# A change to a kernel

A Trainium2 kernel in Tile for eight cores. Each change is traced through the code before it is run; then its result is given, and at the end why.

## The inputs

From the reference program:

~~~python
kernel_name = 'mk_cond_resid_d1_seqx_r2_324d77'
_drawn_inputs = setup_float32
def setup_float32(seed: int=0):
    np.random.seed(seed)
    _w = jnp.asarray
    def _rec_inputs():
        import jax
        import jax.numpy as jnp
        _rk = jax.random.key(0)
        x = 7.22e-05 + 1 * jax.random.normal(jax.random.fold_in(_rk, 1), (16, 512, 1024), jnp.float32)
        _lenS = 512 - jax.random.randint(jax.random.fold_in(_rk, 7), (16,), 0, max(1, 512 // 4) + 1, jnp.int32)
        _lenS2 = 512 - jax.random.randint(jax.random.fold_in(_rk, 8), (16,), 0, max(1, 512 // 4) + 1, jnp.int32)
        cond_2048 = jax.random.bernoulli(jax.random.fold_in(_rk, 11), 0.5063, (16, 1024)).astype(jnp.float32)
        return (x, cond_2048)
    x, cond_2048 = _rec_inputs()
    def _L0_cond_setup():
        import jax, jax.numpy as jnp
        import numpy as np
        NH = 8
        NEG = -1e+30
        key = jax.random.key(0)
        k1, k2, k3, k4 = jax.random.split(key, 4)
        B, D, T = (4, 512, 1024)
        x = jax.random.normal(k1, (B, D, T), dtype=jnp.float32)
        mask = jax.random.randint(k2, (B, T), 0, 2).astype(jnp.float32)
        lim = float(np.sqrt(6.0 / (D + D)))
        Wq = jax.random.uniform(k3, (D, D), dtype=jnp.float32, minval=-lim, maxval=lim)
        Wo = jax.random.uniform(k4, (D, D), dtype=jnp.float32, minval=-lim, maxval=lim)
        return {'x': x, 'mask': mask, 'Wq': Wq, 'Wo': Wo}
    _L0_cond_all = _L0_cond_setup()
    _L0_cond_in = {k: v for k, v in _L0_cond_all.items() if k in ('Wq', 'Wo')}
    del _L0_cond_all
    return {'x': x, 'cond_2048': cond_2048, 'L0_cond_Wq': _L0_cond_in['Wq'], 'L0_cond_Wo': _L0_cond_in['Wo']}
def setup_float32(seed=0):
    import zlib
    import numpy as np
    out = dict(_drawn_inputs(seed))
    spreads = {}
    factors = {}
    for name, (base, spread) in spreads.items():
        noise = np.random.default_rng([zlib.crc32(name.encode()), seed]).standard_normal(out[name].shape)
        drawn = base * np.exp(spread * noise) if base else spread * noise
        out[name] = jnp.asarray(drawn.astype(out[name].dtype))
    for name, factor in factors.items():
        out[name] = (out[name] * factor).astype(out[name].dtype)
    return out
def setup_inputs():
    return {k: jnp.asarray(v).astype(jnp.bfloat16) for k, v in setup_float32(0).items()}
~~~

## The kernel

This version passes the check below.

~~~python
import numpy as np
from concourse import mybir
from concourse.libnrt import get_dma_mask_from_physical, logical_to_physical_core_id
BF = mybir.dt.bfloat16
F16 = mybir.dt.float16
F32 = mybir.dt.float32
I32 = mybir.dt.int32
U16 = mybir.dt.uint16
U32 = mybir.dt.uint32
AF = mybir.ActivationFunctionType
ALU = mybir.AluOpType
AX = mybir.AxisListType
ET = mybir.EngineType
NB = 2
H = 8
DK = 64
D = 512
T = 1024
NS = 576
NSG = 641
MCOL = NSG
UCOL = 0
SCALE = 0.125
QC = [(0, 128), (128, 192), (320, 256)]
TC = [(0, 192), (192, 336), (528, 496)]
TG = [192, 336, 498]
NSW = 128
def input_shard_spec():
    return {
        "x": (("core_a", "core_b", "hbm"), None, None),
        "cond_2048": (("core_a", "core_b", "hbm"), None),
    }
def _consts():
    p = np.arange(128)
    cols = {}
    parts = []
    at = 0
    def put(name, a):
        nonlocal at
        a = np.asarray(a, dtype=np.float32)
        cols[name] = (at, at + a.shape[1])
        parts.append(a)
        at += a.shape[1]
    put("ident", np.eye(128))
    put("upper", (p[:, None] < p[None, :]))
    put("half", np.stack([np.broadcast_to(((p % 16) // 8 == h)[None, :], (128, 128)) for h in range(2)], 1).reshape(128, 256))
    put("sel", np.stack([(p[:, None] == 2 * np.arange(64)[None, :] + h) for h in range(2)], 1).reshape(128, 128))
    put("iota16", np.broadcast_to(np.arange(16)[None], (128, 16)))
    ic = np.concatenate([np.arange(36), np.arange(32, 36), [0]])
    put("iotac", np.broadcast_to(ic[None], (128, 41)))
    put("tval", p[:, None] * 8 + np.arange(8)[None])
    put("slot", np.stack([p, 128 + p, 256 + p, 384 + p, 512 + p % 64], 1))
    return np.concatenate(parts, 1).astype(np.float16), cols
def kernel(tc, ins, outs):
    nc = tc.nc
    out = outs[0]
    x_in, m_in, wq_in, wo_in = ins["x"], ins["cond_2048"], ins["L0_cond_Wq"], ins["L0_cond_Wo"]
    carr, cc_cols = _consts()
    ctab = nc.inline_tensor(carr)
    from contextlib import ExitStack
    es = ExitStack()
    with es:
        recvp = es.enter_context(tc.sbuf_pool(name="recv", bufs=1))
        cp = es.enter_context(tc.sbuf_pool(name="const", bufs=1))
        wp = es.enter_context(tc.sbuf_pool(name="work", bufs=1))
        xp = es.enter_context(tc.sbuf_pool(name="xi", bufs=4))
        bp = es.enter_context(tc.sbuf_pool(name="batch", bufs=2))
        pp = es.enter_context(tc.sbuf_pool(name="probs", bufs=4))
        ps_s = es.enter_context(tc.psum_pool(name="ps_s", bufs=2))
        ps_v = es.enter_context(tc.psum_pool(name="ps_v", bufs=2))
        ps_m = es.enter_context(tc.psum_pool(name="ps_m", bufs=2))
        NCH = NB * 6
        recv = [recvp.tile([128, 7, 2 * TC[k // 2 % 3][1]], BF, name=f"recv{k}") for k in range(NCH - 2)]
        recv += recv[4:6]
        mk = cp.tile([128, NB, 8], BF, name="mk")
        ct = cp.tile([128, carr.shape[1]], F16, name="ct")
        xs = [wp.tile([128, 4, T], BF, name=f"x{b}") for b in range(NB)]
        wq = xp.tile([128, 4, D], BF, name="wq", tag="xi")
        wo = xp.tile([128, 4, D], BF, name="wo", tag="xi")
        with tc.manual_schedule(engines={ET.SP}):
            nc.sync.dma_start(out=mk[:], in_=m_in.rearrange("b (p j) -> p b j", j=8))
            nc.sync.dma_start(out=ct[:], in_=ctab[:, :])
            for pr in range(2):
                nc.sync.dma_start(out=xs[0][:, 2 * pr:2 * pr + 2], in_=x_in[0, 256 * pr:256 * (pr + 1), :].rearrange("(a p) t -> p a t", p=128))
            nc.sync.dma_start(out=wq[:], in_=wq_in.rearrange("(a p) i -> p a i", p=128))
            nc.sync.dma_start(out=wo[:], in_=wo_in.rearrange("(a p) i -> p a i", p=128))
            nc.sync.dma_start(out=xs[1][:], in_=x_in[1].rearrange("(a p) t -> p a t", p=128))
        def cst(name, lo=0, hi=None):
            a, b = cc_cols[name]
            return ct[:, a + lo:(b if hi is None else a + hi)]
        junk = cp.tile([128, 128], BF, name="junk")
        nc.vector.memset(junk[:].bitcast(U32), 0)
        one8 = cp.tile([128, 8], F32, name="one8")
        nc.vector.memset(one8[:], 1.0)
        onem = cp.tile([128, 128], F16, name="onem")
        nc.vector.memset(onem[:], 1.0)
        ident = cp.tile([128, 128], BF, name="ident")
        wqT = cp.tile([128, 4, D], BF, name="wqT")
        woT = cp.tile([128, 4, D], BF, name="woT")
        V = [wp.tile([128, 5, 4, 130], BF, name=f"V{b}") for b in range(NB)]
        bd = [wp.tile([128, 4, 128], BF, name=f"bd{b}") for b in range(NB)]
        qz = [[wp.tile([128, 4, NS], BF, name=f"qz{b}_{e}") for e in range(2)] for b in range(NB)]
        oc = [wp.tile([128, 2, NS + 1, 2], BF, name=f"oc{b}") for b in range(NB)]
        for b in range(NB):
            nc.gpsimd.memset(V[b][:, 4].rearrange("p a b -> p (a b)").bitcast(U32), 0)
            for e in range(2):
                nc.gpsimd.memset(qz[b][e][64 - 64 * e:128 - 64 * e].rearrange("p a b -> p (a b)").bitcast(U32), 0)
        def warm(n):
            for _ in range(n):
                wt = ps_v.tile([128, 512], F32, name="wt", tag="pv")
                nc.tensor.matmul(wt[:], lhsT=junk[:, 0:128], rhs=junk[:].unsqueeze(1).to_broadcast([128, 4, 128]), start=True, stop=True)
        cs = cp.tile([128, NB, 8], F16, name="cs")
        rowtot = cp.tile([128, NB], F16, name="rowtot")
        offs = cp.tile([128, 2, NB], F32, name="offs")
        vi = cp.tile([128, NB, 8], I32, name="vi")
        ab = cp.tile([128, 2, NB, 8], I32, name="ab")
        abf = cp.tile([128, 2, NB, 8], F16, name="abf")
        tm = cp.tile([128, NB, 8], F16, name="tm")
        gidx = [cp.tile([128, 41], U16, name=f"gidx{b}") for b in range(NB)]
        uidx = [[cp.tile([128, -(-TG[c] // 16)], U16, name=f"uidx{b}_{c}") for c in range(3)] for b in range(NB)]
        valid = cp.tile([128, NB, 5], F32, name="valid")
        vm = cp.tile([128, NB, 8], F16, name="vm")
        def number_slots():
            for b in range(NB):
                nc.vector.tensor_tensor_scan(out=cs[:, b], data0=one8[:], data1=mk[:, b], initial=0.0, op0=ALU.mult, op1=ALU.add)
            nc.vector.tensor_copy(out=rowtot[:], in_=cs[:, :, 7])
            off = ps_m.tile([128, 2, NB], F32, name="off", tag="m")
            nc.tensor.matmul(off[:, 0], lhsT=cst("upper"), rhs=rowtot[:], start=True, stop=True)
            nc.tensor.matmul(off[:, 1], lhsT=onem[:], rhs=rowtot[:], start=True, stop=True)
            nc.vector.tensor_copy(out=offs[:], in_=off[:])
            nc.vector.scalar_tensor_tensor(out=vi[:], in0=cs[:], scalar=-1.0, in1=offs[:, 0].unsqueeze(2).to_broadcast([128, NB, 8]), op0=ALU.add, op1=ALU.add)
            nc.vector.tensor_scalar(out=ab[:, 0], in0=vi[:], scalar1=4, scalar2=None, op0=ALU.arith_shift_right)
            nc.vector.tensor_scalar(out=ab[:, 1], in0=vi[:], scalar1=15, scalar2=None, op0=ALU.bitwise_and)
            nc.vector.tensor_copy(out=abf[:], in_=ab[:])
            nc.vector.tensor_tensor(out=tm[:], in0=mk[:], in1=cst("tval").unsqueeze(1).to_broadcast([128, NB, 8]), op=ALU.mult)
        def make_gather_index(b):
            bm = cp.tile([128, 8, 16], F16, name="bm")
            am = cp.tile([128, 8, 41], F16, name="am")
            bmr = cp.tile([128, 8, 8, 16], F16, name="bmr")
            nc.vector.tensor_tensor(out=bm[:], in0=cst("iota16").unsqueeze(1).to_broadcast([128, 8, 16]), in1=abf[:, 1, b].unsqueeze(2).to_broadcast([128, 8, 16]), op=ALU.is_equal)
            nc.vector.tensor_tensor(out=bm[:], in0=bm[:], in1=tm[:, b].unsqueeze(2).to_broadcast([128, 8, 16]), op=ALU.mult)
            nc.vector.tensor_copy(out=bmr[:], in_=bm[:].unsqueeze(2).to_broadcast([128, 8, 8, 16]))
            nc.vector.tensor_tensor(out=am[:], in0=cst("iotac").unsqueeze(1).to_broadcast([128, 8, 41]), in1=abf[:, 0, b].unsqueeze(2).to_broadcast([128, 8, 41]), op=ALU.is_equal)
            gp = ps_m.tile([128, 41], F32, name="gp", tag="m")
            for j in range(8):
                nc.tensor.matmul(gp[:], lhsT=bmr[:, j].rearrange("p a c -> p (a c)"), rhs=am[:, j], start=j == 0, stop=j == 7)
            nc.vector.tensor_copy(out=gidx[b][:], in_=gp[:])
        def make_output_index(b):
            um = cp.tile([128, 2, 128], F16, name="um")
            nc.vector.scalar_tensor_tensor(out=vm[:, b], in0=vi[:, b], scalar=1.0, in1=mk[:, b], op0=ALU.add, op1=ALU.mult)
            for h in range(2):
                nc.vector.tensor_tensor(out=um[:, h].rearrange("p (a j) -> p a j", j=8), in0=vm[:, b].unsqueeze(1).to_broadcast([128, 16, 8]), in1=cst("half", 128 * h, 128 * h + 128).rearrange("p (a j) -> p a j", j=8), op=ALU.mult)
            up = ps_m.tile([128, 64], F32, name="up", tag="m")
            for h in range(2):
                nc.tensor.matmul(up[:], lhsT=um[:, h], rhs=cst("sel", 64 * h, 64 * h + 64), start=h == 0, stop=h == 1)
            for c in range(3):
                w = uidx[b][c].shape[1]
                lo = TC[c][0] // 16
                top = float(QC[c][0] + QC[c][1])
                m = min(w, 64 - lo)
                if m < w:
                    nc.vector.memset(uidx[b][c][:], 0)
                nc.vector.tensor_scalar_min(out=uidx[b][c][:, 0:m], in0=up[:, lo:lo + m], scalar1=top)
        def transpose_weight(src, dst, its, acts):
            for it in its:
                tp = ps_m.tile([128, D], BF, name="tp", tag="m")
                for ot in range(4):
                    nc.tensor.transpose(tp[:, 128 * ot:128 * (ot + 1)], src[:, ot, 128 * it:128 * (it + 1)], ident[:])
                if it in acts:
                    nc.scalar.copy(out=dst[:, it], in_=tp[:])
                else:
                    nc.vector.tensor_copy(out=dst[:, it], in_=tp[:])
        xc = [None] * NB
        xsum = [cp.tile([128, 4], F32, name=f"xsum{b}") for b in range(NB)]
        xi = {}
        def interleave(b, dt, act):
            pr, e = dt // 2, dt % 2
            if e == 0:
                xi[b, pr] = xp.tile([128, T, 2], BF, name="xi", tag="xi")
            if act:
                nc.scalar.activation(out=xi[b, pr][:, :, e], in_=xs[b][:, dt], func=AF.Copy, accum_out=xsum[b][:, dt:dt + 1])
            else:
                nc.vector.tensor_scalar(out=xi[b, pr][:, :, e], in0=xs[b][:, dt], scalar1=1.0, scalar2=None, op0=ALU.mult, op1=ALU.add, accum_out=xsum[b][:, dt:dt + 1])
        def gather_x(b, pr):
            if pr == 0:
                xc[b] = bp.tile([128, 2, NSG + 1, 2], BF, name="xc", bufs=1)
            nc.gpsimd.indirect_copy(
                out=xc[b][:, pr, 0:NSG, :].bitcast(U32).rearrange("p a b -> p (a b)"),
                data=xi[b, pr][:].bitcast(U32).rearrange("p a b -> p (a b)"),
                idxs=gidx[b][:, 0:41], i_know_this_is_slow=True)
        def mark_valid(b):
            nc.vector.tensor_scalar(out=valid[:, b], in0=cst("slot"), scalar1=offs[:, 1, b:b + 1], scalar2=None, op0=ALU.is_lt)
            nc.gpsimd.tensor_copy(out=V[b][:, 0:4, :, 0:130:129], in_=valid[:, b, 0:4].unsqueeze(2).unsqueeze(3).to_broadcast([128, 4, 4, 2]))
            for e in range(2):
                r = slice(64 * e, 64 * e + 64)
                nc.gpsimd.tensor_copy(out=V[b][r, 4, :, 129 * e:129 * e + 1], in_=valid[r, b, 4:5].unsqueeze(1).to_broadcast([64, 4, 1]))
        def vproj(b, vp, st, dts):
            for dt in dts:
                nc.tensor.matmul(vp, lhsT=xc[b][:, dt // 2, 128 * st:128 * (st + 1), dt % 2], rhs=wqT[:, dt], start=dt == 0, stop=dt == 3)
        def vstore(b, vp, st, act):
            v3 = vp.rearrange("p (h d) -> p h d", h=4)
            vld = valid[:, b, st:st + 1]
            if st < 4:
                if act:
                    nc.scalar.activation(out=V[b][:, st, :, 1:129], in_=v3, func=AF.Copy, scale=vld)
                else:
                    nc.vector.tensor_scalar(out=V[b][:, st, :, 1:129], in0=v3, scalar1=vld, scalar2=None, op0=ALU.mult)
            else:
                for e in range(2):
                    r = slice(64 * e, 64 * e + 64)
                    nc.vector.tensor_scalar(out=V[b][r, st, :, 1 + 64 * e:65 + 64 * e], in0=v3[r, :, 64 * e:64 * e + 64], scalar1=vld[r], scalar2=None, op0=ALU.mult)
        def transpose_q(b, hp, act):
            tp = ps_m.tile([128, 640], BF, name="tq", tag="m")
            for st in range(5):
                nc.tensor.transpose(tp[:, 128 * st:128 * (st + 1)], V[b][:, st, hp, 1:129], ident[:])
            if act:
                nc.scalar.copy(out=qz[b][0][0:64, hp], in_=tp[0:64, 0:576])
            else:
                nc.vector.tensor_copy(out=qz[b][0][0:64, hp], in_=tp[0:64, 0:576])
            nc.vector.tensor_copy(out=qz[b][1][64:128, hp, 0:512], in_=tp[64:128, 0:512])
            nc.vector.tensor_copy(out=bd[b][:, hp], in_=tp[:, 512:640])
            nc.vector.tensor_copy(out=qz[b][1][64:128, hp, 512:576], in_=tp[64:128, 576:640])
        def uniform_rows(b):
            for pr in range(2):
                nc.vector.tensor_scalar_mul(out=xc[b][:, pr, MCOL, :], in0=xsum[b][:, 2 * pr:2 * pr + 2], scalar1=1.0 / T)
            qm = ps_m.tile([128, 8], F32, name="qm", tag="m")
            for mt in range(4):
                for dt in range(4):
                    nc.tensor.matmul(qm[:, mt:mt + 1], lhsT=wqT[:, dt, 128 * mt:128 * (mt + 1)], rhs=xc[b][:, dt // 2, MCOL, dt % 2:dt % 2 + 1], start=dt == 0, stop=dt == 3)
            qms = bp.tile([128, 4], BF, name="qms")
            nc.vector.tensor_copy(out=qms[:], in_=qm[:, 0:4])
            return qms
        def uniform_out(b, qms):
            om = ps_m.tile([128, 8], F32, name="om", tag="m")
            for mt in range(4):
                for hp in range(4):
                    nc.tensor.matmul(om[:, mt:mt + 1], lhsT=woT[:, hp, 128 * mt:128 * (mt + 1)], rhs=qms[:, hp:hp + 1], start=hp == 0, stop=hp == 3)
            nc.vector.tensor_copy(out=oc[b][:, :, UCOL, :], in_=om[:, 0:4].rearrange("p (a e) -> p a e", e=2))
        class Chunk:
            def __init__(s, b, c):
                s.b, s.c = b, c
                s.q0, s.qn = QC[c]
                s.nt = -(-s.qn // 128)
                s.w = s.qn // s.nt
                s.kpt = min(4, 512 // s.qn)
                s.P = {}
                s.ctxT = None
            def units(s):
                u = [(s, hp, k0) for hp in range(4) for k0 in range(0, 4, s.kpt)]
                u.insert(2 if (s.b, s.c) == (0, 0) else 0, (s, -1, 0))
                return u
        def fill(u):
            s, hp, k0 = u
            b, q0, qn = s.b, s.q0, s.qn
            sp = ps_s.tile([128, 2, 512], F32, name="s", tag="s")
            if hp < 0:
                for h in range(4):
                    o = sp[:, h // 2, (h % 2) * qn:(h % 2 + 1) * qn]
                    for e in range(2):
                        nc.tensor.matmul(o, lhsT=bd[b][:, h], rhs=qz[b][e][:, h, q0:q0 + qn], start=e == 0, stop=e == 1)
                P = pp.tile([128, 4, qn], BF, name="P4", bufs=2)
                nc.scalar.activation(out=P[:].rearrange("p (a b) q -> p a (b q)", a=2), in_=sp[:, :, 0:2 * qn], func=AF.Exp, scale=SCALE)
                s.P4 = P
            else:
                for kt in range(s.kpt):
                    for e in range(2):
                        nc.tensor.matmul(sp[:, e, kt * qn:(kt + 1) * qn], lhsT=qz[b][e][:, hp, 128 * (k0 + kt):128 * (k0 + kt + 1)], rhs=qz[b][e][:, hp, q0:q0 + qn], start=True, stop=True)
                P = pp.tile([128, 2, s.kpt, qn], BF, name="P", tag="P")
                nc.scalar.activation(out=P[:].rearrange("p e k q -> p e (k q)"), in_=sp[:, :, 0:s.kpt * qn], func=AF.Exp, scale=SCALE)
                s.P[hp, k0] = P
        def pv(s, hp):
            b = s.b
            o2 = ps_v.tile([128, 2, 130], F32, name="pv", tag="pv")
            s.cn = getattr(s, "cn", {})
            cn = s.cn[hp] = bp.tile([128, 2, 2, DK], BF, name="cn")
            rc = bp.tile([128, 2, 2], F32, name="rc")
            nt, w = s.nt, s.w
            for ti in range(nt):
                o = ti * w
                for e in range(2):
                    for kt in range(5):
                        src = s.P[hp, kt // s.kpt * s.kpt][:, e, kt % s.kpt, o:o + w] if kt < 4 else s.P4[:, hp, o:o + w]
                        nc.tensor.matmul(o2[0:w, ti, 65 * e:65 * e + 65], lhsT=src, rhs=V[b][:, kt, hp, 65 * e:65 * e + 65], start=kt == 0, stop=kt == 4)
            nc.vector.reciprocal(rc[0:w, 0:nt], o2[0:w, 0:nt, 0:130:129])
            nc.vector.tensor_tensor(out=cn[0:w, 0:nt], in0=o2[0:w, 0:nt, 1:129].rearrange("p t (e d) -> p t e d", e=2), in1=rc[0:w, 0:nt].unsqueeze(3).to_broadcast([w, nt, 2, DK]), op=ALU.mult)
        def tail(s, hp):
            if s.ctxT is None:
                s.ctxT = bp.tile([128, 4, s.qn], BF, name="ctxT", tag=f"ctxT")
            tp = ps_m.tile([128, s.qn], BF, name="tc", tag="m")
            w = s.w
            for ti in range(s.nt):
                nc.tensor.transpose(tp[:, ti * w:ti * w + w], s.cn[hp][0:w, ti].rearrange("p e d -> p (e d)"), ident[0:w, 0:w])
            nc.vector.tensor_copy(out=s.ctxT[:, hp], in_=tp[:])
        def wo_proj(s, pr):
            b, c, q0, qn = s.b, s.c, s.q0, s.qn
            t0, tw = TC[c]
            op = ps_m.tile([128, 2, qn], F32, name="op", tag="m")
            for e in range(2):
                for hp in range(4):
                    nc.tensor.matmul(op[:, e], lhsT=woT[:, hp, 256 * pr + 128 * e:256 * pr + 128 * e + 128], rhs=s.ctxT[:, hp], start=hp == 0, stop=hp == 3)
            nc.vector.tensor_copy(out=oc[b][:, pr, 1 + q0:1 + q0 + qn, :].rearrange("p q e -> p e q"), in_=op[:])
            g = bp.tile([128, TG[c], 2], BF, name=f"g{c}", tag="g", bufs=1)
            nc.gpsimd.indirect_copy(
                out=g[:].bitcast(U32).rearrange("p a b -> p (a b)"),
                data=oc[b][:, pr, 0:1 + q0 + qn].bitcast(U32).rearrange("p a b -> p (a b)"),
                idxs=uidx[b][c][:], i_know_this_is_slow=True)
            y = bp.tile([128, 2, tw], BF, name=f"y{c}", tag="y", bufs=3)
            nc.gpsimd.tensor_tensor(out=y[:], in0=xs[b][:, 2 * pr:2 * pr + 2, t0:t0 + tw], in1=g[:, 0:tw, :].rearrange("p t e -> p e t"), op=ALU.add)
            ship((s.b * 3 + s.c) * 2 + pr, s.b, s.c, pr, y)
        def out_view(core, b, c, pr):
            t0, tw = TC[c]
            return out[core * NB + b].rearrange("(a p) t -> p a t", p=128)[:, 2 * pr:2 * pr + 2, t0:t0 + tw]
        link = [None, None]
        links = es.enter_context(ExitStack())
        def open_link(n, ks):
            links.close()
            link[0] = links.enter_context(tc.collective(replica_groups=[list(range(8))], shared_outs=[recv[k][:] for k in ks], sems=len(ks), stream=f"s{n}"))
            link[1] = ks[0]
        def ship(k, b, c, pr, y):
            yf = y[:].rearrange("p a t -> p (a t)")
            if k == 0:
                open_link(0, range(10))
            if k == 10:
                open_link(1, range(10, 12))
            cc, sem = link[0], link[0].sems[k - link[1]]
            for arm in tc.SwitchCoreId([ET.Pool, ET.SP], n=NSW):
                me = arm.logical % 8
                root = logical_to_physical_core_id(arm.logical - me, arm.node_id_4)
                if me == 0:
                    cc.wait_entry_barrier(synchronizes=[])
                    tot = 0
                    for r in range(1, 8):
                        ph = logical_to_physical_core_id(arm.logical + r, arm.node_id_4)
                        tot += bin(get_dma_mask_from_physical(ph, root)).count("1")
                    nc.sync.dma_start(out=out_view(0, b, c, pr), in_=y[:])
                    cc.wait_inc(sem, tot, acquire=[recv[k][:]])
                    for r in range(1, 8):
                        nc.sync.dma_start(out=out_view(r, b, c, pr), in_=recv[k][:, r - 1].rearrange("p (a t) -> p a t", a=2))
                else:
                    mask = get_dma_mask_from_physical(int(arm) % 128, root)
                    cc.remote_dma(recv[k][:, me - 1], yf, remote_sem=sem, pid=root % 8, routing_id=arm.pa.rid, dma_engine_mask=mask)
        with tc.manual_schedule(engines={ET.PE, ET.DVE, ET.Activation, ET.Pool}):
            warm(6)
            number_slots()
            nc.vector.tensor_copy(out=ident[:], in_=cst("ident"))
            warm(8)
            make_gather_index(0)
            for b in range(NB):
                mark_valid(b)
            warm(5)
            for dt in range(4):
                interleave(0, dt, dt < 3)
            for pr in range(2):
                gather_x(0, pr)
            transpose_weight(wq, wqT, range(4), (1, 3))
            va = [ps_s.tile([128, 2, 512], F32, name="s", tag="s") for _ in range(2)]
            v4 = ps_m.tile([128, D], F32, name="vp", tag="m")
            vps = [va[st // 2][:, st % 2] for st in range(4)] + [v4[:]]
            for st in range(5):
                vproj(0, vps[st], st, (0, 1))
            make_gather_index(1)
            for b in range(NB):
                make_output_index(b)
            for st in range(5):
                vproj(0, vps[st], st, (2, 3))
            for st in range(5):
                vstore(0, vps[st], st, st % 2 == 0)
            chunks = [Chunk(b, c) for b in range(NB) for c in range(3)]
            units = [u for s in chunks for u in s.units()]
            qm = {}
            def vpiece(st):
                vp = ps_m.tile([128, D], F32, name="vp", tag="m")
                vproj(1, vp[:], st, range(4))
                vstore(1, vp[:], st, False)
            extra = {}
            def place(i, f):
                extra.setdefault(i, []).append(f)
            transpose_q(0, 0, True)
            fill(units[0])
            for hp in range(1, 4):
                transpose_q(0, hp, True)
            place(1, lambda: transpose_weight(wo, woT, (0, 1), ()))
            place(2, lambda: transpose_weight(wo, woT, (2, 3), ()))
            place(3, lambda: qm.update({0: uniform_rows(0)}))
            place(4, lambda: uniform_out(0, qm[0]))
            for dt in range(4):
                place(7 + dt // 2, lambda dt=dt: interleave(1, dt, dt % 2 == 0))
            place(8, lambda: gather_x(1, 0))
            place(8, lambda: gather_x(1, 1))
            for st in range(5):
                place(12 + st, lambda st=st: vpiece(st))
            for hp in range(4):
                place(17 + hp, lambda hp=hp: transpose_q(1, hp, False))
            place(20, lambda: qm.update({1: uniform_rows(1)}))
            place(21, lambda: uniform_out(1, qm[1]))
            later = {}
            done = set()
            for i, (s, hp, k0) in enumerate(units):
                if i + 1 < len(units):
                    fill(units[i + 1])
                for f in later.pop(i, []):
                    f()
                for f in extra.pop(i, []):
                    f()
                ready = [h for h in range(4) if (s, h) not in done and hasattr(s, "P4") and all((h, k) in s.P and units.index((s, h, k)) <= i for k in range(0, 4, s.kpt))]
                if units.index((s, -1, 0)) > i:
                    ready = []
                for h in ready:
                    done.add((s, h))
                    pv(s, h)
                    later.setdefault(i + 1, []).append(lambda s=s, h=h: tail(s, h))
                    if h == 3:
                        later.setdefault(i + 2, []).append(lambda s=s: wo_proj(s, 0))
                        later.setdefault(i + 2, []).append(lambda s=s: wo_proj(s, 1))
            for i in sorted(later):
                for f in later[i]:
                    f()
~~~

## The check

Each version is built for the chip and then run in the instruction-level simulator with its race detector on. The run must end, and the outputs must be finite and agree with the reference within bounds. A version can fail by a data race, a semaphore race, a deadlock, NaN or inf, wrong values, a read of memory that it has not written, or a refusal by the build. The simulator fills memory that was never written with NaN and refuses most reads of bytes that still belong to an earlier tile. Tile gives a tile its slot at its first write; tiles of one tag take their slots in the order in which the code first writes them, while other ready work may be reordered; a deadlock over slots is found when the kernel is built. The race detector takes semaphore waits and drains, with what follows from them, as order. Queue order serves between TensorE's matmuls and transposes, except in the row-tile case below; on another engine it does not order a compute instruction's write after an earlier compute instruction's read, whatever the distance. It also counts as data races, when nothing orders them, two engines on one PSUM bank and 32-partition quadrant, reads included; two matmuls from different row tiles of one tiling mode into one bank and quadrant; and two Pool instructions in which different Q7 cores both read or both write the same 16 partitions, the cores being counted from each operand's start partition. A wait on an engine's compute instruction covers its earlier compute instructions. Most reads of SBUF or PSUM bytes last written under another tensor's name are refused, padding included.

## Change 1, to the kernel above

~~~diff
--- before.py
+++ after.py
@@ -63,7 +63,7 @@
         recvp = es.enter_context(tc.sbuf_pool(name="recv", bufs=1))
         cp = es.enter_context(tc.sbuf_pool(name="const", bufs=1))
         wp = es.enter_context(tc.sbuf_pool(name="work", bufs=1))
-        xp = es.enter_context(tc.sbuf_pool(name="xi", bufs=4))
+        xp = es.enter_context(tc.sbuf_pool(name="xi", bufs=5))
         bp = es.enter_context(tc.sbuf_pool(name="batch", bufs=2))
         pp = es.enter_context(tc.sbuf_pool(name="probs", bufs=4))
         ps_s = es.enter_context(tc.psum_pool(name="ps_s", bufs=2))
@@ -82,7 +82,7 @@
             nc.sync.dma_start(out=ct[:], in_=ctab[:, :])
             for pr in range(2):
                 nc.sync.dma_start(out=xs[0][:, 2 * pr:2 * pr + 2], in_=x_in[0, 256 * pr:256 * (pr + 1), :].rearrange("(a p) t -> p a t", p=128))
-            nc.sync.dma_start(out=wq[:], in_=wq_in.rearrange("(a p) i -> p a i", p=128))
+                nc.sync.dma_start(out=wq[:, :, 256 * pr:256 * pr + 256], in_=wq_in.rearrange("(a p) i -> p a i", p=128)[:, :, 256 * pr:256 * pr + 256])
             nc.sync.dma_start(out=wo[:], in_=wo_in.rearrange("(a p) i -> p a i", p=128))
             nc.sync.dma_start(out=xs[1][:], in_=x_in[1].rearrange("(a p) t -> p a t", p=128))
         def cst(name, lo=0, hi=None):
@@ -101,7 +101,7 @@
         bd = [wp.tile([128, 4, 128], BF, name=f"bd{b}") for b in range(NB)]
         qz = [[wp.tile([128, 4, NS], BF, name=f"qz{b}_{e}") for e in range(2)] for b in range(NB)]
         oc = [wp.tile([128, 2, NS + 1, 2], BF, name=f"oc{b}") for b in range(NB)]
-        for b in range(NB):
+        def clear_pads(b):
             nc.gpsimd.memset(V[b][:, 4].rearrange("p a b -> p (a b)").bitcast(U32), 0)
             for e in range(2):
                 nc.gpsimd.memset(qz[b][e][64 - 64 * e:128 - 64 * e].rearrange("p a b -> p (a b)").bitcast(U32), 0)
@@ -127,32 +127,35 @@
             off = ps_m.tile([128, 2, NB], F32, name="off", tag="m")
             nc.tensor.matmul(off[:, 0], lhsT=cst("upper"), rhs=rowtot[:], start=True, stop=True)
             nc.tensor.matmul(off[:, 1], lhsT=onem[:], rhs=rowtot[:], start=True, stop=True)
+            nc.vector.tensor_tensor(out=tm[:], in0=mk[:], in1=cst("tval").unsqueeze(1).to_broadcast([128, NB, 8]), op=ALU.mult)
+            nc.vector.tensor_copy(out=ident[:], in_=cst("ident"))
             nc.vector.tensor_copy(out=offs[:], in_=off[:])
             nc.vector.scalar_tensor_tensor(out=vi[:], in0=cs[:], scalar=-1.0, in1=offs[:, 0].unsqueeze(2).to_broadcast([128, NB, 8]), op0=ALU.add, op1=ALU.add)
             nc.vector.tensor_scalar(out=ab[:, 0], in0=vi[:], scalar1=4, scalar2=None, op0=ALU.arith_shift_right)
             nc.vector.tensor_scalar(out=ab[:, 1], in0=vi[:], scalar1=15, scalar2=None, op0=ALU.bitwise_and)
             nc.vector.tensor_copy(out=abf[:], in_=ab[:])
-            nc.vector.tensor_tensor(out=tm[:], in0=mk[:], in1=cst("tval").unsqueeze(1).to_broadcast([128, NB, 8]), op=ALU.mult)
-        def make_gather_index(b):
-            bm = cp.tile([128, 8, 16], F16, name="bm")
-            am = cp.tile([128, 8, 41], F16, name="am")
-            bmr = cp.tile([128, 8, 8, 16], F16, name="bmr")
+        bmr = [cp.tile([128, 8, 8, 16], F16, name=f"bmr{b}") for b in range(NB)]
+        am = [cp.tile([128, 8, 41], F16, name=f"am{b}") for b in range(NB)]
+        um = [cp.tile([128, 2, 128], F16, name=f"um{b}") for b in range(NB)]
+        def gather_digits(b):
+            bm = cp.tile([128, 8, 16], F16, name=f"bm{b}")
             nc.vector.tensor_tensor(out=bm[:], in0=cst("iota16").unsqueeze(1).to_broadcast([128, 8, 16]), in1=abf[:, 1, b].unsqueeze(2).to_broadcast([128, 8, 16]), op=ALU.is_equal)
+            nc.vector.tensor_tensor(out=am[b][:], in0=cst("iotac").unsqueeze(1).to_broadcast([128, 8, 41]), in1=abf[:, 0, b].unsqueeze(2).to_broadcast([128, 8, 41]), op=ALU.is_equal)
             nc.vector.tensor_tensor(out=bm[:], in0=bm[:], in1=tm[:, b].unsqueeze(2).to_broadcast([128, 8, 16]), op=ALU.mult)
-            nc.vector.tensor_copy(out=bmr[:], in_=bm[:].unsqueeze(2).to_broadcast([128, 8, 8, 16]))
-            nc.vector.tensor_tensor(out=am[:], in0=cst("iotac").unsqueeze(1).to_broadcast([128, 8, 41]), in1=abf[:, 0, b].unsqueeze(2).to_broadcast([128, 8, 41]), op=ALU.is_equal)
+            nc.vector.tensor_copy(out=bmr[b][:], in_=bm[:].unsqueeze(2).to_broadcast([128, 8, 8, 16]))
+        def gather_index(b):
             gp = ps_m.tile([128, 41], F32, name="gp", tag="m")
             for j in range(8):
-                nc.tensor.matmul(gp[:], lhsT=bmr[:, j].rearrange("p a c -> p (a c)"), rhs=am[:, j], start=j == 0, stop=j == 7)
+                nc.tensor.matmul(gp[:], lhsT=bmr[b][:, j].rearrange("p a c -> p (a c)"), rhs=am[b][:, j], start=j == 0, stop=j == 7)
             nc.vector.tensor_copy(out=gidx[b][:], in_=gp[:])
-        def make_output_index(b):
-            um = cp.tile([128, 2, 128], F16, name="um")
+        def output_digits(b):
             nc.vector.scalar_tensor_tensor(out=vm[:, b], in0=vi[:, b], scalar=1.0, in1=mk[:, b], op0=ALU.add, op1=ALU.mult)
             for h in range(2):
-                nc.vector.tensor_tensor(out=um[:, h].rearrange("p (a j) -> p a j", j=8), in0=vm[:, b].unsqueeze(1).to_broadcast([128, 16, 8]), in1=cst("half", 128 * h, 128 * h + 128).rearrange("p (a j) -> p a j", j=8), op=ALU.mult)
+                nc.vector.tensor_tensor(out=um[b][:, h].rearrange("p (a j) -> p a j", j=8), in0=vm[:, b].unsqueeze(1).to_broadcast([128, 16, 8]), in1=cst("half", 128 * h, 128 * h + 128).rearrange("p (a j) -> p a j", j=8), op=ALU.mult)
+        def output_index(b):
             up = ps_m.tile([128, 64], F32, name="up", tag="m")
             for h in range(2):
-                nc.tensor.matmul(up[:], lhsT=um[:, h], rhs=cst("sel", 64 * h, 64 * h + 64), start=h == 0, stop=h == 1)
+                nc.tensor.matmul(up[:], lhsT=um[b][:, h], rhs=cst("sel", 64 * h, 64 * h + 64), start=h == 0, stop=h == 1)
             for c in range(3):
                 w = uidx[b][c].shape[1]
                 lo = TC[c][0] // 16
@@ -183,13 +186,14 @@
                 nc.vector.tensor_scalar(out=xi[b, pr][:, :, e], in0=xs[b][:, dt], scalar1=1.0, scalar2=None, op0=ALU.mult, op1=ALU.add, accum_out=xsum[b][:, dt:dt + 1])
         def gather_x(b, pr):
             if pr == 0:
-                xc[b] = bp.tile([128, 2, NSG + 1, 2], BF, name="xc", bufs=1)
+                xc[b] = bp.tile([128, 2, NSG + 1, 2], BF, name="xc")
             nc.gpsimd.indirect_copy(
                 out=xc[b][:, pr, 0:NSG, :].bitcast(U32).rearrange("p a b -> p (a b)"),
                 data=xi[b, pr][:].bitcast(U32).rearrange("p a b -> p (a b)"),
                 idxs=gidx[b][:, 0:41], i_know_this_is_slow=True)
         def mark_valid(b):
             nc.vector.tensor_scalar(out=valid[:, b], in0=cst("slot"), scalar1=offs[:, 1, b:b + 1], scalar2=None, op0=ALU.is_lt)
+        def valid_columns(b):
             nc.gpsimd.tensor_copy(out=V[b][:, 0:4, :, 0:130:129], in_=valid[:, b, 0:4].unsqueeze(2).unsqueeze(3).to_broadcast([128, 4, 4, 2]))
             for e in range(2):
                 r = slice(64 * e, 64 * e + 64)
@@ -210,7 +214,7 @@
                     r = slice(64 * e, 64 * e + 64)
                     nc.vector.tensor_scalar(out=V[b][r, st, :, 1 + 64 * e:65 + 64 * e], in0=v3[r, :, 64 * e:64 * e + 64], scalar1=vld[r], scalar2=None, op0=ALU.mult)
         def transpose_q(b, hp, act):
-            tp = ps_m.tile([128, 640], BF, name="tq", tag="m")
+            tp = (ps_v if act and hp % 2 else ps_m).tile([128, 640], BF, name="tq", tag="pv" if act and hp % 2 else "m")
             for st in range(5):
                 nc.tensor.transpose(tp[:, 128 * st:128 * (st + 1)], V[b][:, st, hp, 1:129], ident[:])
             if act:
@@ -340,31 +344,42 @@
                     mask = get_dma_mask_from_physical(int(arm) % 128, root)
                     cc.remote_dma(recv[k][:, me - 1], yf, remote_sem=sem, pid=root % 8, routing_id=arm.pa.rid, dma_engine_mask=mask)
         with tc.manual_schedule(engines={ET.PE, ET.DVE, ET.Activation, ET.Pool}):
+            clear_pads(0)
             warm(6)
             number_slots()
-            nc.vector.tensor_copy(out=ident[:], in_=cst("ident"))
             warm(8)
-            make_gather_index(0)
+            gather_digits(0)
+            gather_index(0)
             for b in range(NB):
                 mark_valid(b)
-            warm(5)
-            for dt in range(4):
-                interleave(0, dt, dt < 3)
-            for pr in range(2):
-                gather_x(0, pr)
-            transpose_weight(wq, wqT, range(4), (1, 3))
+            interleave(0, 0, True)
+            interleave(0, 1, True)
+            gather_x(0, 0)
+            warm(2)
+            transpose_weight(wq, wqT, (0, 1), (1,))
+            interleave(0, 2, True)
+            interleave(0, 3, False)
+            gather_x(0, 1)
+            valid_columns(0)
+            clear_pads(1)
+            valid_columns(1)
+            warm(3)
+            transpose_weight(wq, wqT, (2, 3), (3,))
             va = [ps_s.tile([128, 2, 512], F32, name="s", tag="s") for _ in range(2)]
             v4 = ps_m.tile([128, D], F32, name="vp", tag="m")
             vps = [va[st // 2][:, st % 2] for st in range(4)] + [v4[:]]
             for st in range(5):
                 vproj(0, vps[st], st, (0, 1))
-            make_gather_index(1)
+            gather_digits(1)
             for b in range(NB):
-                make_output_index(b)
+                output_digits(b)
+            interleave(1, 0, True)
+            interleave(1, 1, False)
             for st in range(5):
                 vproj(0, vps[st], st, (2, 3))
             for st in range(5):
-                vstore(0, vps[st], st, st % 2 == 0)
+                vstore(0, vps[st], st, st in (0, 2, 3))
+            warm(4)
             chunks = [Chunk(b, c) for b in range(NB) for c in range(3)]
             units = [u for s in chunks for u in s.units()]
             qm = {}
@@ -376,17 +391,21 @@
             def place(i, f):
                 extra.setdefault(i, []).append(f)
             transpose_q(0, 0, True)
+            transpose_q(0, 1, True)
             fill(units[0])
-            for hp in range(1, 4):
-                transpose_q(0, hp, True)
+            place(0, lambda: transpose_q(0, 2, True))
+            place(0, lambda: transpose_q(0, 3, True))
+            place(1, lambda: gather_index(1))
+            place(1, lambda: gather_x(1, 0))
             place(1, lambda: transpose_weight(wo, woT, (0, 1), ()))
+            place(2, lambda: output_index(0))
             place(2, lambda: transpose_weight(wo, woT, (2, 3), ()))
             place(3, lambda: qm.update({0: uniform_rows(0)}))
             place(4, lambda: uniform_out(0, qm[0]))
-            for dt in range(4):
-                place(7 + dt // 2, lambda dt=dt: interleave(1, dt, dt % 2 == 0))
-            place(8, lambda: gather_x(1, 0))
-            place(8, lambda: gather_x(1, 1))
+            place(6, lambda: output_index(1))
+            place(8, lambda: interleave(1, 2, True))
+            place(9, lambda: interleave(1, 3, True))
+            place(9, lambda: gather_x(1, 1))
             for st in range(5):
                 place(12 + st, lambda st=st: vpiece(st))
             for hp in range(4):
@@ -396,7 +415,7 @@
             later = {}
             done = set()
             for i, (s, hp, k0) in enumerate(units):
-                if i + 1 < len(units):
+                if 0 < i + 1 < len(units):
                     fill(units[i + 1])
                 for f in later.pop(i, []):
                     f()
@@ -408,10 +427,11 @@
                 for h in ready:
                     done.add((s, h))
                     pv(s, h)
-                    later.setdefault(i + 1, []).append(lambda s=s, h=h: tail(s, h))
+                    lag = 1 if s.kpt == 4 else 2
+                    later.setdefault(i + lag, []).append(lambda s=s, h=h: tail(s, h))
                     if h == 3:
-                        later.setdefault(i + 2, []).append(lambda s=s: wo_proj(s, 0))
-                        later.setdefault(i + 2, []).append(lambda s=s: wo_proj(s, 1))
+                        later.setdefault(i + lag + 1, []).append(lambda s=s: wo_proj(s, 0))
+                        later.setdefault(i + lag + 1, []).append(lambda s=s: wo_proj(s, 1))
             for i in sorted(later):
                 for f in later[i]:
                     f()
~~~

### Trace

**Step 1. The diff, hunk by hunk.**
- `xp` goes from 4 to 5 slots of tag `xi`.
- The `wq` load is split into two column halves inside the `pr` loop.
- The Pool memsets of `V[b][:, 4]` and `qz` become `clear_pads(b)`, called in the manual schedule.
- `number_slots` now writes `tm` and `ident` earlier.
- `bmr`, `am`, `um` and `bm` get one tile per batch in `cp`. Both index builders are split into digits (DVE) and matmul with copy (PE, DVE).
- `xc` loses `bufs=1` and takes two slots from `bp`.
- `mark_valid` is split; its Pool copies become `valid_columns`.
- `transpose_q` with `act` and odd `hp` takes PSUM tag `pv` in `ps_v`.
- The prologue, `place` calls and `vstore` engines are reordered. `tail` and `wo_proj` get `lag`.

**Step 2. Split load.** The `pr` = 0, 1 halves cover columns 0-255 and 256-511 of all four `a` blocks. `transpose_weight(wq, wqT, (0, 1), ...)` reads columns 0-255, and (2, 3) reads 256-511. Every byte is written by SP under the name `wq` before Tile lets PE read it. Complete.

**Step 3. Do five `xi` slots deadlock?** First writes in order are `wq`, `wo`, xi(0,0), xi(0,1), xi(1,0), then xi(1,1) at `place(8)`. Five fit at once. The sixth needs the release of one tile; `wq` is last read by the prologue transposes, which precede it on PE. No cycle.

**Step 4. Pads and Pool order.** For batch 1, Pool runs `clear_pads(1)` and then `valid_columns(1)`. The copy `V[b][r, 4, :, 129 * e:129 * e + 1]` with `e = 1` starts at partition 64, so cores 0-3 overwrite bytes that cores 4-7 cleared. This needs a wait or an explicit drain between the two Pool instructions. Both touch the tile `V1`, so the dependency is a tracked write after write, and Tile generates the semaphore. `valid` comes from `mark_valid` on DVE earlier. `vstore` for batch 0 follows `clear_pads(0)` and `valid_columns(0)` in trace order, so its writes into slot 4 cannot be cleared later.

**Step 5. Index tiles.** `gather_digits(0)` writes `bm0`, `am0` and `bmr0`; `gather_index(0)` multiplies `bmr[b][:, j]` by `am[b][:, j]` for j = 0 to 7 with start at 0 and stop at 7. `tm` is written in `number_slots` before the multiply. For batch 1 the digits are made in the prologue, the matmul at `place(1)`, directly before `gather_x(1, 0)` in the same list. `output_digits` fills `um0` and `um1`. `output_index(0)` runs at 2 and its first reader, `wo_proj` of chunk (0,0), at 6. `output_index(1)` runs at 6; its first use is past unit 27. Nothing is read unwritten.

**Step 6. Gathers of batch 1.** xi(1,0) gets `interleave(1, 0)` and `(1, 1)` in the prologue, and its gather is at 1. xi(1,1) gets its halves at 8 and 9; `place(9)` lists the second interleave before `gather_x(1, 1)`. `vpiece` starts at 12. `uniform_rows(1)` at 20 reads all four `xsum1` columns, complete by 9. Columns to 639 are read and 641 gathered, with `MCOL` = 641 written by `uniform_rows`. The order holds.

**Step 7. Transposes and the first units.** Chunk (0,0) has the units hp0, hp1, -1, hp2, hp3. `fill(units[0])` follows transposes 0 and 1. At i = 0 `fill(units[1])` needs hp 1 only, then extras transpose 2 and 3. At i = 1 `fill(units[2])` reads all of `bd0` and `qz0`. The `tq` tile is 1280 bytes, inside a bank, and all 640 columns are written before being read. In `ps_v` it comes after the warm tiles and before the first `pv` at i = 2, each released by its own readers. ACT and DVE reads of one `tq` lie in one tensor, which Tile serializes by bank.

**Step 8. Lag.** Chunk (0,1) occupies units 5-13 with kpt = 2: `pv` at 7, 9, 11, 13 and tails at 9, 11, 13, 15. At 9 the popped tail of h = 0 comes before `pv` h = 1, so at most one earlier `cn` is pending against two slots. `wo_proj` runs at 16; chunk (0,2) makes its first tail at 18. Across to chunk (1,0), the last `pv` of (0,2) is at 22, its tail at 24 precedes `pv` at 24, and `wo_proj` at 25 was queued before the new tail. The final entries, tail 47 and `wo_proj` 48, run in the sorted loop. The ships keep the order k = 0 to 11.

**Step 9. PSUM during the prologue.** `va` takes both `ps_s` slots and `v4` one `ps_m` slot until `vstore`. Between the two `vproj` rounds no `ps_m` tile is asked for now. Banks remain 4 + 2 + 2 = 8. ACT takes st 0, 2, 3 and DVE 1, 4, each in a separate bank.

**Step 10. SBUF space, bytes per partition, rounded up to 32.**
- `recv`: four of 5376, four of 9408, two of 13888: 86912.
- `const`: `ct` 1440, `wqT` and `woT` 8192, `bmr` 4096, `am` 1344, `um` 1024, `bm` 512, the rest 1888: 18496.
- `work`: `xs` 16384, `V` 10432, `bd` 2048, `qz` 18432, `oc` 9280: 56576.
- `xi`: 5 × 4096 = 20480.
- `batch`: `xc` 2 × 5152 = 10304, `ctxT` 4096, `y` 5952, `g` 2016, `cn` 1024, `qms` and `rc` 128: 23520.
- `probs`: `P` 8192, `P4` 4096: 12288.

The sum is 218272. The growth is 4096 for `xi`, 5152 for `xc` and 3488 for index tiles, 12736 in all, so the version before stood at 205536.

**Step 11. Against which limit?** The Trainium skill's SBUF page gives 224 KiB active less 16 KiB of DMA descriptor scratch, about 208 KiB or 212992 bytes. The version before fits with 7456 to spare; the new one is 5280 over. Could slots be shared? The pools stay open on one `ExitStack`, each named tile has its own tag, and `recv10` and `recv11` are already counted as aliases. No line shrinks the sum. Against the bare 229376 it would fit, but no printed line gives up the scratch.

**Step 12. Weighing.** Order, indices, PSUM and slots close in steps 2 to 9. The riskiest moved access for those is the Pool overwrite in step 4, closed by Tile's tracking of `V1`. What remains is allocation: `bufs=5` on `xi`, the second `xc` slot and the doubled index tiles together exceed the usable partition. It would be met in the build, before any instruction runs. Doubt remains only in whether the scratch is reserved in full here. The forecast is a refusal for lack of space.

Verdict before the run: the build refuses it (chance of passing: 42 in 100).

### Result

The version was refused by the build.

~~~text
ValueError: Not enough space for pool "probs" with 12 kb per partition, max_allocated=0 in MemoryType.SB. There was 6.6875 kb per partition left
Pool allocated at kernel.py:79
~~~

## Trying a fix

Steps 10 to 12 found it: the message puts `probs` at 12 kb, the trace's 12288 bytes, with 6.6875 kb or 6848 left. The shortfall is 5440 bytes against the trace's 5280. One `xi` slot gives 4096 and a shared `bmr` slot 2048: 6144. The second `xc` stays, since `gather_x(1, 0)` precedes `uniform_rows(0)` and with one slot would wait for it.

~~~diff
--- before.py
+++ after.py
@@ -64,5 +64,5 @@
         cp = es.enter_context(tc.sbuf_pool(name="const", bufs=1))
         wp = es.enter_context(tc.sbuf_pool(name="work", bufs=1))
-        xp = es.enter_context(tc.sbuf_pool(name="xi", bufs=5))
+        xp = es.enter_context(tc.sbuf_pool(name="xi", bufs=4))
         bp = es.enter_context(tc.sbuf_pool(name="batch", bufs=2))
         pp = es.enter_context(tc.sbuf_pool(name="probs", bufs=4))
@@ -135,5 +135,5 @@
             nc.vector.tensor_scalar(out=ab[:, 1], in0=vi[:], scalar1=15, scalar2=None, op0=ALU.bitwise_and)
             nc.vector.tensor_copy(out=abf[:], in_=ab[:])
-        bmr = [cp.tile([128, 8, 8, 16], F16, name=f"bmr{b}") for b in range(NB)]
+        bmr = [cp.tile([128, 8, 8, 16], F16, name=f"bmr{b}", tag="bmr") for b in range(NB)]
         am = [cp.tile([128, 8, 41], F16, name=f"am{b}") for b in range(NB)]
         um = [cp.tile([128, 2, 128], F16, name=f"um{b}") for b in range(NB)]
~~~

The two edits free 6144 bytes against 5440 missing, so `probs` fits with 704 to spare. The fifth `xi` tile, xi(1,0), is first written after the last transposes of `wq`, and `bmr1` after the matmuls of `gather_index(0)`; neither release waits for later work, so no slot deadlock should arise. The remaining risk is a fault in the reordered Pool or PSUM work that the refusal hid. A pass is likely. Chance of passing: 86 in 100.

The patched version passed the check.

The run confirms that 6144 freed bytes suffice; the patched version was not run on a chip. The patch cures the space fault. It gives up the fifth `xi` slot and the second `bmr` buffer, so `interleave(1, 0, True)` and `gather_digits(1)` wait for a release. The two hunks were not tested apart, and a single `xc` slot with this order was not tested. `am`, with the same lifetimes as `bmr`, is another place to share a slot.

## Why change 1 failed

The rule comes from the message and the code: the sizes per partition of all SBUF pools must fit together, because in this kernel every pool stays open on one `ExitStack` and, with no `offset=`, slots are shared only within a tag. Before the change, four `xi` slots, one `xc` slot and index tiles shared by both batches kept the kernel at 205536 bytes, with about 7296 spare.

On a chip. The build refuses this version, so no program exists and nothing reaches a chip.

The trace in hindsight. Steps 10 and 11 decided it, by the right cause; the totals in step 10 recount, with the growth of 12736.

Step 11 is false in two figures that rest on a limit of 212992. "it is 5280 over" should be 5440, and "fits with 7456 to spare" should be about 7296. The pools ahead of "probs" come to 205984, which with the 6848 left implies a budget of 212832; the message does not name what takes the 160 bytes between that and 212992. Also false is "each named tile has its own tag": `wq`, `wo` and the `xi` tiles share tag `xi`. A shared tag for `bmr0` and `bmr1` likewise serves in the patched version.

The result settles the doubt of step 12: the scratch, or as much, is withheld, since against 229376 the version would have fitted.

The unit numbers in step 8 recount: `pv` at 7, 9, 11, 13, the last tail at 47 and `wo_proj` at 48. Three details elsewhere are false, without effect on the outcome. Step 3 places the sixth `xi` tile on PE, but its first write is `interleave(1, 2, True)` on ACT. Step 7 says that `fill(units[2])` reads all of `qz0`, but it reads only columns 0 to 127 of each head pair. It also gives the warm tiles readers; they have none, and their matmul is their only access.

No second fault showed: with the space found, the reordered prologue, the lag and the split index builders passed, with only the shared `bmr` tag and the fourfold `xi` changed.

To carry over. When a change adds slots to a tag or splits shared scratch tiles per batch in a kernel whose pools already nearly fill SBUF, add up every pool per partition in padded bytes against roughly 208 KiB, leaving a small margin under it.
